# A change to a kernel

A Trainium2 kernel in raw Bass. Each change is traced through the code before it is run; then its result is given, and at the end why.

## The inputs

From the reference program:

~~~python
kernel_name = 'mk_xattn_ffn_d4_seqx_r8_6b9866'
~~~

The reference program's inputs, by name, type and shape:

~~~text
x: float32 [32, 56, 128]
ctx_512: float32 [32, 1500, 64]
L0_xattn_Wq: float32 [128, 1024]
L0_xattn_Wk: float32 [64, 1024]
L0_xattn_Wv: float32 [64, 1024]
L0_xattn_Wo: float32 [1024, 128]
L0_xattn_bo: float32 [128]
L0_ffn_Wgate: float32 [128, 8]
L0_ffn_bgate: float32 [8]
L0_ffn_W1: float32 [8, 128, 256]
L0_ffn_b1: float32 [8, 256]
L0_ffn_W2: float32 [8, 128, 256]
L0_ffn_b2: float32 [8, 256]
L0_ffn_Wg: float32 [8, 256, 256]
L0_ffn_bg: float32 [8, 256]
L0_ffn_Wl: float32 [8, 256, 256]
L0_ffn_bl: float32 [8, 256]
L0_ffn_W3: float32 [8, 256, 128]
L0_ffn_b3: float32 [8, 128]
L1_xattn_Wq: float32 [128, 128]
L1_xattn_Wkv: float32 [256, 64]
L1_xattn_Wo: float32 [128, 128]
L1_ffn_rhs: float32 [128, 128]
L2_xattn_Wq: float32 [128, 128]
L2_xattn_bq: float32 [128]
L2_xattn_Wk: float32 [64, 128]
L2_xattn_bk: float32 [128]
L2_xattn_Wv: float32 [64, 128]
L2_xattn_bv: float32 [128]
L2_xattn_Wo: float32 [128, 128]
L2_xattn_bo: float32 [128]
L2_ffn_w_freq_real: float32 [128, 128]
L2_ffn_w_freq_imag: float32 [128, 128]
L2_ffn_bias: float32 [128]
L3_xattn_ln1_g: float32 [128]
L3_xattn_ln1_b: float32 [128]
L3_xattn_ln2_g: float32 [128]
L3_xattn_ln2_b: float32 [128]
L3_xattn_a1_wq: float32 [16, 128, 32]
L3_xattn_a1_wk: float32 [16, 128, 32]
L3_xattn_a1_wv: float32 [16, 128, 32]
L3_xattn_a1_li1_w: float32 [512, 128]
L3_xattn_a1_li1_b: float32 [128]
L3_xattn_a1_lnx_g: float32 [128]
L3_xattn_a1_lnx_b: float32 [128]
L3_xattn_a1_lny_g: float32 [128]
L3_xattn_a1_lny_b: float32 [128]
L3_xattn_a1_ln3_g: float32 [128]
L3_xattn_a1_ln3_b: float32 [128]
L3_xattn_a1_li2_w: float32 [128, 512]
L3_xattn_a1_li2_b: float32 [512]
L3_xattn_a1_li3_w: float32 [512, 128]
L3_xattn_a1_li3_b: float32 [128]
L3_xattn_a2_wq: float32 [16, 128, 32]
L3_xattn_a2_wk: float32 [16, 64, 32]
L3_xattn_a2_wv: float32 [16, 64, 32]
L3_xattn_a2_li1_w: float32 [512, 128]
L3_xattn_a2_li1_b: float32 [128]
L3_xattn_a2_lnx_g: float32 [128]
L3_xattn_a2_lnx_b: float32 [128]
L3_xattn_a2_lny_g: float32 [64]
L3_xattn_a2_lny_b: float32 [64]
L3_xattn_a2_ln3_g: float32 [128]
L3_xattn_a2_ln3_b: float32 [128]
L3_xattn_a2_li2_w: float32 [128, 512]
L3_xattn_a2_li2_b: float32 [512]
L3_xattn_a2_li3_w: float32 [512, 128]
L3_xattn_a2_li3_b: float32 [128]
L3_ffn_router_w: float32 [16, 128]
L3_ffn_router_b: float32 [16]
L3_ffn_w1: float32 [512, 128]
L3_ffn_b1: float32 [512]
L3_ffn_w2: float32 [128, 512]
L3_ffn_b2: float32 [128]
~~~

## The kernel

This version passes the check below. Parts that the changes do not touch are left out, as marked.

~~~python
from contextlib import ExitStack
import concourse.bass as bass
from concourse import mybir
F32 = mybir.dt.float32
BF16 = mybir.dt.bfloat16
ALU = mybir.AluOpType
ACT = mybir.ActivationFunctionType
AX = mybir.AxisListType
B, NQ, D = 32, 56, 128
NP = B // 2
M, C = 1500, 64
KT, KP = 12, 125
H = 16
HQ = H * NQ
# ... lines 15 to 20 stand in the diff
    def __init__(self, new_sem):
        self.new_sem = new_sem
        self.q = {e: [] for e in ("pe", "act", "dve", "pool", "sp")}
        self.pending = {e: [] for e in self.q}
        self.seen = {e: {} for e in self.q}
        self.dma_count = {}
        self.stores = []
        self.era = 0
        self.start_era("in")
    def start_era(self, name):
        self.sem = {e: self.new_sem(f"{name}_{e}") for e in ("pe", "act", "dve", "pool")}
        self.count = {e: 0 for e in self.sem}
    def put(self, e, fn, *waits, sig=True):
        need = []
        if e == "pool" and self.count[e]:
            waits += ([(self.sem[e], self.count[e])],)
        for w in self.pending[e] + list(waits):
            for s, v in (w if isinstance(w, list) else [w]):
                if self.seen[e].get(s.name, 0) < v:
                    self.seen[e][s.name] = v
                    need.append((s, v))
        self.pending[e] = []
        if not sig:
            self.q[e].append((need, fn, None, 0))
            return []
        self.count[e] += 1
        self.q[e].append((need, fn, self.sem[e], 1))
        return [(self.sem[e], self.count[e])]
    def dma(self, sem, out, in_, *waits, e="sp"):
        need = []
        for w in self.pending[e] + list(waits):
            for s, v in w:
                if self.seen[e].get(s.name, 0) < v:
                    self.seen[e][s.name] = v
                    need.append((s, v))
        self.pending[e] = []
        self.dma_count[sem.name] = self.dma_count.get(sem.name, 0) + 16
        self.q[e].append((need, lambda g: g.dma_start(out, in_), sem, 16))
        return [(sem, self.dma_count[sem.name])]
    def all_done(self):
        return [(self.sem[e], self.count[e]) for e in self.sem if self.count[e]]
    def fence(self):
        done = self.all_done()
        for e in self.pending:
            self.pending[e] = self.pending[e] + [done]
# ... lines 66 to 72 left out
def build(nc, a, out):
    with ExitStack() as ctx:
        def sb(name, shape, dt=F32):
            return ctx.enter_context(nc.sbuf_tensor(name, shape, dt))
        def sem(name):
            return ctx.enter_context(nc.semaphore(name))
        P = Prog(sem)
        put = P.put
        def mm(o, l, r, start, stop, *w, sig=True):
            return put("pe", lambda g: g.matmul(o, l, r, start=start, stop=stop, skip_group_check=True), *w, sig=sig)
        def tr(o, i, idn, *w, sig=True):
            return put("pe", lambda g: g.transpose(o, i, idn), *w, sig=sig)
        def act(o, i, f, *w, bias=0.0, scale=1.0):
            return put("act", lambda g: g.activation(o, i, f, bias=bias, scale=scale), *w)
        def tt(e, o, x, y, op, *w):
            return put(e, lambda g: g.tensor_tensor(o, x, y, op), *w)
        def ts(o, x, s1, s2, op0, op1, *w, e="dve"):
            if s2 is None:
                return put(e, lambda g: g.tensor_scalar(o, x, s1, None, op0), *w)
            return put(e, lambda g: g.tensor_scalar(o, x, s1, s2, op0, op1), *w)
        def stt(o, x, s, y, op0, op1, *w):
            return put("dve", lambda g: g.scalar_tensor_tensor(out=o, in0=x, scalar=s, in1=y, op0=op0, op1=op1), *w)
        def red(o, x, op, *w, negate=False, mag=False):
            return put("dve", lambda g: g.tensor_reduce(o, x, AX.X, op, negate=negate, apply_absolute_value=mag), *w)
        def cp(e, o, x, *w):
            if e == "act":
                return act(o, x, ACT.Copy, *w)
            return put(e, lambda g: g.tensor_copy(o, x), *w)
        def zero(e, o, v=0.0):
            return put(e, lambda g: g.memset(o, v))
        ps = ctx.enter_context(nc.psum_tensor("ps", [128, 4096], F32))
        def bank(k, n=512):
            return ps[:, 512 * k:512 * k + n]
        x = sb("x", [128, NP, D])
        xn = sb("xn", [128, NP, D])
        xT = sb("xT", [128, NP * 128])
        idf = sb("idf", [128, 128])
        idb = sb("idb", [128, 128], BF16)
        one = sb("one", [128, 128])
        crow = sb("crow", [1, 128])
# ... lines 113 to 117 left out
        mhalf = sb("mhalf", [128, NP])
        small = sb("small", [128, 64])
        big = sb("big", [128, 21504])
        wa = sb("wa", [128, H * 128])
        wb = sb("wb", [128, H * 128])
        wst = sb("wst", [128, 6144])
        Qh = big[:, 0:7168].bitcast(BF16).rearrange("p (b n) -> p b n", b=HB)
        Ql = big[:, 7168:14336].bitcast(BF16).rearrange("p (b n) -> p b n", b=HB)
        O = big[:, 14336:21504].rearrange("p (b j c) -> p b j c", b=HB, j=NJ)
        cTs = sb("cTs", [128, 2 * M])
        cT = [cTs[:, M * i:M * i + M] for i in range(2)]
        cx = sb("cx", [128, 7608])
        cs = [cx[:, 750 * i:750 * i + 750].bitcast(BF16) for i in range(3)]
        chx = [cx[0:67, 2250 + 750 * i:3000 + 750 * i].bitcast(BF16) for i in range(2)]
        cn = [cx[0:KP, 3750 + 768 * i:4518 + 768 * i].rearrange("p (t c) -> p t c", t=KT) for i in range(2)]
        cnb = [cx[0:KP, 5286 + 774 * i:6060 + 774 * i].bitcast(BF16).rearrange("p (t c) -> p t c", t=KT) for i in range(3)]
# ... lines 134 to 139 stand in the diff
        rden = [sb(f"rden{i}", [128, NJ]) for i in range(2)]
        s_in = sem("s_in")
        s_w = sem("s_w")
        s_e = [sem("s_e0"), sem("s_e1")]
# ... lines 144 to 150 stand in the diff
        free = [[] for _ in range(8)]
        turn = [0]
        def take():
            k = turn[0] % 8
            turn[0] += 1
            return k, free[k]
        def evac_e(n):
            return "act" if n % 2 else "dve"
        zx = zero("dve", x[:, :, :])
        zm = zero("pool", mhalf[:, :], -0.5)
        zo = zero("pool", one[:, :], 1.0)
# ... lines 162 to 196 left out
        def tok8(t, c):
            return t[:, 512 * c:512 * c + 512].rearrange("p (b q) -> p b q", q=64)[:, :, 0:NQ]
        def q8(k):
            return bank(k, 448).rearrange("p (b q) -> p b q", q=NQ)
        def fold(n, nd, wq, wk, wv, wo, dup, ready):
# ... lines 202 to 215 left out
            for h0 in range(0, H, 4):
                k, w = take()
                for h in range(h0, h0 + 4):
                    t = mm(bank(k)[0:n, 128 * (h - h0):128 * (h - h0) + 128], wv[0:nd, h, :], wo[0:nd, h, :], True, True,
                           w, ready, sig=(h == h0 + 3))
# ... lines 221 to 223 left out
        def load_w(names, ready=[]):
            views, at, t = [], 0, []
            for name in names:
                d, h, n = a[name].shape
                v = wst[0:d, at:at + h * n].rearrange("d (h n) -> d h n", h=h)
                at += h * n
                t = P.dma(s_w, v, a[name], ready)
                views.append(v)
            return views, t
        def rows_in(names):
            at, t, o = 0, [], []
            for name in names:
                n = a[name].shape[1]
                t = P.dma(s_w, rowb[0:1, at:at + n], a[name])
                o.append(rowb[0:1, at:at + n])
                at += n
# ... lines 240 to 436 stand in the diff
            for k in range(8):
                free[k] = []
        ctxN, ctxT = a["ctxN"], a["ctxT"]
        (wq, wk, wv), tw = load_w(["L0q", "L0k", "L0v"])
        wo0 = big[0:64, 0:2048].rearrange("d (h n) -> d h n", h=H)
        P.dma(s_w, wo0, a["L0o"])
        tw = P.dma(s_w, crow[:, :], a["L0bo"])
        n = layernorm(x, xn)
# ... lines 445 to 451 stand in the diff
        tri = wst[:, 4224:4224 + 64].rearrange("p (i j) -> p i j", i=E)
        P.dma(s_w, tri, a["tri8"])
        b3 = wst[0:E, 4352:4480]
        P.dma(s_w, b3, a["b3"])
        ebias = wst[:, 4480:4480 + 64].rearrange("p (e k) -> p e k", e=E)
        tw = P.dma(s_w, ebias, a["ebias"])
        ew = [wst[:, 0:2048], wst[:, 2048:4096]]
        ew3 = [wst[:, 4608:4864], wst[:, 4864:5120]]
# ... lines 460 to 466 left out
        def rank_sel(val, nb, ne, top, tri_, sel, ready, g1, g2):
# ... lines 468 to 470 left out
            for p in range(nb):
                t1 = tt("dve", g1[:, p], vj[:, p], vi[:, p], ALU.is_ge, ready)
                t2 = tt("dve", g2[:, p], vj[:, p], vi[:, p], ALU.is_gt, ready)
                t1 = tt("dve", g1[:, p], g1[:, p], tri_, ALU.mult, t1)
                t2 = tt("dve", g1[:, p], g1[:, p], g2[:, p], ALU.max, t1, t2)
# ... lines 476 to 489 left out
        free[k] = t
        t_s = rank_sel(lg, NP, E, 2, tri, sel, t, g1, g2)
        t1 = red(small[:, 0:NP], lg, ALU.max, t)
        t1 = tt("dve", lg, lg, small[:, 0:NP].unsqueeze(2).broadcast_to([128, NP, E]), ALU.subtract, t1, t_s)
        t1 = act(lg, lg, ACT.Exp, t1)
        t1 = tt("dve", comb, lg, sel, ALU.mult, t1, t_s)
        t2 = red(small[:, 16:16 + NP], comb, ALU.add, t1)
        t2 = put("dve", lambda g: g.reciprocal(small[:, 32:32 + NP], small[:, 16:16 + NP]), t2)
        t_c = tt("dve", comb, comb, small[:, 32:32 + NP].unsqueeze(2).broadcast_to([128, NP, E]), ALU.mult, t2)
        for g4 in range(4):
            k, w = take()
            for q in range(4):
                t = tr(bank(k)[0:E, 128 * q:128 * q + 128], comb[:, 4 * g4 + q, :], idf[:, :], w, t_c, sig=(q == 3))
            free[k] = cp("act", combT[:, 512 * g4:512 * g4 + 512], bank(k)[0:E, :], t)
        t_ct = free[k]
        t_acc = {}
        for p in range(NP):
            k, w = take()
            t = mm(bank(k, 128), combT[:, 128 * p:128 * p + 128], b3, True, True, w, t_ct)
            free[k] = t_acc[p] = tt("dve", x[:, p, :], x[:, p, :], bank(k, 128), ALU.add, t)
        z1 = [big[:, 0:896], big[:, 896:1792]]
        zz = [big[:, 1792:2688], big[:, 2688:3584]]
# ... lines 512 to 517 stand in the diff
            s = e % 2
            w1 = ew[s][:, 0:256]
            w2 = ew[s][:, 256:512]
            wg = ew[s][:, 512:1024].rearrange("p (k n) -> p k n", k=2)
            wl = ew[s][:, 1024:1536].rearrange("p (k n) -> p k n", k=2)
# ... lines 523 to 528 stand in the diff
                    cols = slice(128 * f, 128 * f + 128)
                    half = slice(448 * f, 448 * f + 448)
                    k1, w = take()
                    t1 = mm(bank(k1, 448), w1[:, cols], tok8(xT, c), True, True, w, te[e])
                    k2, w = take()
                    t2 = mm(bank(k2, 448), w2[:, cols], tok8(xT, c), True, True, w)
                    free[k1] = act(z1[u][:, half], bank(k1, 448), ACT.Identity, t1, z_use[u], bias=ebias[:, e, f:f + 1])
                    free[k2] = stt(zz[u][:, half], bank(k2, 448), ebias[:, e, 2 + f:3 + f], z1[u][:, half],
                                   ALU.add, ALU.mult, t2, free[k1], z_use[u])
                    t_zf += free[k2]
                t_o = []
                for f in range(2):
                    cols = slice(128 * f, 128 * f + 128)
                    half = slice(448 * f, 448 * f + 448)
                    k1, w = take()
                    for i in range(2):
                        t1 = mm(bank(k1, 448), wg[:, i, cols], zz[u][:, 448 * i:448 * i + 448], i == 0, i == 1,
                                w, t_zf[0:i + 1], sig=(i == 1))
                    k2, w = take()
                    for i in range(2):
                        t2 = mm(bank(k2, 448), wl[:, i, cols], zz[u][:, 448 * i:448 * i + 448], i == 0, i == 1,
                                w, sig=(i == 1))
                    ta = act(sg[u][:, half], bank(k1, 448), ACT.Sigmoid, t1, o_use[u], bias=ebias[:, e, 4 + f:5 + f])
                    tb = stt(sg[u][:, half], bank(k1, 448), ebias[:, e, 4 + f:5 + f], sg[u][:, half], ALU.add, ALU.mult, ta)
# ... lines 553 to 560 left out
                for q in range(4):
                    p = 4 * c + q
                    for i in range(2):
                        t = mm(bank(k)[:, 128 * q:128 * q + 128], oo[u][:, 512 * i + 128 * q:512 * i + 128 * q + 128],
                               w3[:, i, :], i == 0, i == 1, w, t_o, sig=(i == 1))
                    if q == 3:
                        o_use[u] = t
                        te_use = t
                for q in range(4):
                    p = 4 * c + q
                    t_acc[p] = stt(x[:, p, :], bank(k)[:, 128 * q:128 * q + 128], comb[:, p, e:e + 1], x[:, p, :],
                                   ALU.mult, ALU.add, o_use[u], t_acc[p])
                    r += t_acc[p]
# ... lines 574 to 579 stand in the diff
        tw = P.dma(s_w, wo1, a["L1o"])
        t0 = zero("pool", crow[:, :])
        n = layernorm(x, xn)
# ... lines 583 to 589 stand in the diff
        qf = big[:, 0:2048].rearrange("p (b d) -> p b d", b=NP)
        xq = big[:, 2048:3072].bitcast(BF16)
        rq = wst[:, 128:256]
        rqb = wst[:, 256:320].bitcast(BF16)
        dg = wst[:, 384:512]
        rsb = wst[:, 512:640]
        amax = small[:, 0:17]
        scl = small[:, 17:34]
        inv = small[:, 34:51]
        t1 = red(amax[:, 0:NP], xn[:, :, :], ALU.max, sum(n, []), mag=True)
        t2 = red(amax[:, 16:17], rT, ALU.max, tw, mag=True)
        t = ts(scl, amax, 1e-12, 1.0 / 127.0, ALU.max, ALU.mult, t1, t2)
# ... lines 602 to 612 left out
        free[k] = t_r
# ... lines 614 to 617 left out
        free[k] = t_b
# ... lines 619 to 624 left out
        (wq, wk, wv), tw = load_w(["L2q", "L2k", "L2v"])
# ... lines 626 to 629 left out
        (bo2,), tw = rows_in(["L2bo"])
        n = layernorm(x, xn)
        transpose_all(xn, n, (xT, None, None))
        fold(64, 8, wq, wk, wv, wo2, True, tw)
        k, w = take()
        for h in range(H):
            for r in range(2):
                t = mm(bank(k)[64 * r:64 * r + 64, h:h + 1], wk[0:8, h, :], bqv[:, 0, h:h + 1], True, True, w, tw)
        qbias = small[:, 0:H]
        free[k] = cp("dve", qbias, bank(k, H), t)
        k, w = take()
        mm(bank(k, 128)[0:1], one[0:1, 0:1], bo2, True, False, w, sig=False)
        for h in range(H):
# ... lines 643 to 649 stand in the diff
        P.dma(s_w, wf, a["wfreq"])
        tw = P.dma(s_w, crow[:, :], a["L2bias"])
        n = layernorm(x, xn)
        t_x = transpose_all(xn, n, (xT, None, None))
        tq = wst[:, 640:896].rearrange("p (k n) -> p k n", k=2)
        mat = wst[:, 896:1024]
        cosm, sinm, nsin = dft[:, 0, :], dft[:, 1, :], dft[:, 2, :]
        k, w = take()
        mm(bank(k, 128), wf[:, 0, :], cosm, True, False, w, tw)
        mm(bank(k, 128), wf[:, 1, :], sinm, False, True)
        mm(bank(k)[:, 128:256], wf[:, 0, :], sinm, True, False)
        nw = ts(wst[:, 1024:1152], wf[:, 1, :], -1.0, None, ALU.mult, None, tw)
        t = mm(bank(k)[:, 128:256], wst[:, 1024:1152], cosm, False, True, nw)
        t = ts(tq, bank(k, 256).rearrange("p (k n) -> p k n", k=2), 1.0 / 128.0, None, ALU.mult, None, t)
        free[k] = t
        k, w = take()
        mm(bank(k, 128), tq[:, 0, :], cosm, True, False, w, t)
        t = mm(bank(k, 128), tq[:, 1, :], sinm, False, True)
        free[k] = t_m = cp("act", mat, bank(k, 128), t)
        for p in range(NP):
            k, w = take()
# ... lines 671 to 718 stand in the diff
        xn2 = sb("xn2", [128, NP, D])
        load_v("L3vec", vec[:, :])
        gb = cx[:, 2048:2816].rearrange("p (k n) -> p k n", k=6)
        tw = load_v("L3bc", gb)
        Lx = cx[:, 0:2048].rearrange("p (b d) -> p b d", b=NP)
        yb = xn
        yTt = cTs[:, 0:2048]
        def affine(buf, g, b, ready):
            done = []
            for p in range(NP):
                t = tt("pool", buf[:, p, :], buf[:, p, :], g, ALU.mult, ready[p], tw)
                done.append(tt("pool", buf[:, p, :], buf[:, p, :], b, ALU.add, t))
            return done
        def mlp(src, dst, v0, l2, l3, brow, twm):
# ... lines 733 to 735 left out
            zs = [zero("pool", h) for h in hid]
# ... lines 737 to 755 left out
        (wq, wk, wv), _ = load_w(["a1q", "a1k", "a1v"])
        woa = big[0:32, 0:2048].rearrange("d (h n) -> d h n", h=H)
        P.dma(s_w, woa, a["a1o"])
        (a1b1, a1b3, a2b1, a2b3), tw = rows_in(["a1b1", "a1b3", "a2b1", "a2b3"])
# ... lines 760 to 774 left out
        tw = P.dma(s_w, maskt, a["mask"])
# ... lines 776 to 780 left out
        OT = [big[:, 17024 + 2048 * i:17024 + 2048 * i + 2048].rearrange("c (h q) -> c h q", h=H) for i in range(2)]
        zs = [zero("pool", o) for o in OT]
        OT_use = [[], []]
        for b0 in range(0, B, HB):
# ... lines 785 to 852 left out
        tw = P.dma(s_w, l3, a["a1l3"])
# ... lines 854 to 857 left out
        layer("L3f")
        (wq, wk, wv), tw = load_w(["a2q", "a2k", "a2v"])
        woa = big[0:32, 0:2048].rearrange("d (h n) -> d h n", h=H)
        tw = P.dma(s_w, woa, a["a2o"])
        n = layernorm(Lx, xn2)
        n = affine(xn2, gb[:, 4, :], gb[:, 5, :], n)
        P.fence()
        for p in range(NP):
            tt("pool", x[:, p, :], x[:, p, :], xn2[:, p, :], ALU.add)
        cp("act", crow[:, :], a2b1)
        n = layernorm(xn2, xn)
# ... lines 869 to 875 stand in the diff
        tw = P.dma(s_w, l3, a["a2l3"])
        for p in range(NP):
            t = tt("pool", x[:, p, :], x[:, p, :], xn2[:, p, :], ALU.add)
        P.pending["dve"].append(t)
        mlp(xn2, x, 12, l2, l3, a2b3, tw)
        layer("L4")
        rw = wst[:, 0:16]
        P.dma(s_w, rw, a["routerT"])
        f1 = wst[:, 128:640].rearrange("p (m n) -> p m n", m=4)
        P.dma(s_w, f1, a["w1T"])
        f2 = wst[:, 640:1152].rearrange("p (m n) -> p m n", m=4)
# ... lines 887 to 895 left out
        tw = P.dma(s_w, rbr, a["routerb"])
# ... lines 897 to 909 left out
        free[k] = t
# ... lines 911 to 926 left out
        zs = [zero("pool", h) for h in hid]
# ... lines 928 to 984 left out
    def rows(w, d):
        return w.reshape(H, d, w.shape[1]).transpose(1, 0, 2)
# ... lines 987 to 1026 left out
    zero = np.zeros(128, np.float32)
# ... lines 1028 to 1057 left out
~~~

## The check

Each version is built for the chip and then run in the instruction-level simulator with its race detector on. The run must end, and the outputs must be finite and agree with the reference within bounds. A version can fail by a data race, a semaphore race, a deadlock, NaN or inf, wrong values, a read of memory that it has not written, or a refusal by the build. The simulator fills memory that was never written with NaN and refuses most reads of bytes that still belong to an earlier tile.

## Change 1, to the kernel above

~~~diff
--- before.py
+++ after.py
@@ -15,6 +15,7 @@
 NJ = HQ // 128
 HB = 16
 EPS = 1e-5
+ACT_J = ()
 E, F = 8, 256
 RND = 12582912.0
 class Prog:
@@ -134,6 +135,8 @@
         pf = [wst[:, HQ * i:HQ * i + HQ] for i in range(3)]
         pl = [wst[:, 2688 + 448 * i:3136 + 448 * i].bitcast(BF16) for i in range(3)]
         raw = [wst[:, 4032 + 903 * i:4935 + 903 * i].rearrange("p (j c) -> p j c", j=NJ) for i in range(2)]
+        mb = cTs
+        mf = cTs
         mx = [sb(f"mx{i}", [128, NJ, 3]) for i in range(2)]
         nm = [sb(f"nm{i}", [128, 3, NJ]) for i in range(2)]
         m3 = [sb(f"m3{i}", [128, NJ, 3], BF16) for i in range(2)]
@@ -144,7 +147,8 @@
         s_cT = [sem("s_cT0"), sem("s_cT1")]
         s_cn = [sem("s_cn0"), sem("s_cn1")]
         s_sT = [sem("s_sT0"), sem("s_sT1")]
-        s_sn = [sem("s_sn0"), sem("s_sn1")]
+        s_sn = [sem("s_sn0"), sem("s_sn1"), sem("s_sn2")]
+        s_bc = sem("s_bc")
         s_out = sem("s_out")
         yT = nc.dram_tensor("ynT", [B, C, M], F32).ap()
         yN = nc.dram_tensor("ynN", [B, KP, KT * C], F32).ap()
@@ -240,197 +244,231 @@
             return o, t
         wbv = wb[:, :].rearrange("p (h n) -> p h n", h=H)
         wav = wa[:, :].rearrange("p (h n) -> p h n", h=H)
-        def cross(name, scale, srcN, srcT, qsrc, add_to, bias=None):
-            def project(b0):
-                for c in range(HB // 8):
-                    for h in range(H):
-                        k, w = take()
-                        t = mm(bank(k, 448), wav[:, h, :], tok8(qsrc, b0 // 8 + c), True, True, w)
-                        o = slice(8 * c, 8 * c + 8), slice(NQ * h, NQ * h + NQ)
-                        bq = 0.0 if bias is None else bias[:, h:h + 1]
-                        t1 = act(Qh[:, o[0], o[1]], q8(k), ACT.Identity, t, bias=bq)
-                        bl = 0.0 if bias is None else bias[0:64, h:h + 1]
-                        t2 = stt(Ql[0:64, o[0], o[1]], q8(k)[0:64], bl, Qh[0:64, o[0], o[1]],
-                                 ALU.add, ALU.subtract, t, t1)
-                        free[k] = t1 + t2
-            def attend(b0):
-                cT_free, cn_free = [[], []], [[], []]
-                cs_use, chx_use = [[], [], []], [[], []]
-                cnb_use = [[], [], []]
-                t_cT, t_cn, t_cs, t_cl, t_chx, t_cnb, t_cnl = {}, {}, {}, {}, {}, {}, {}
-                s1_free = [[], []]
-                s2_free = [[], [], []]
-                n1, n2 = [0], [0]
-                t_max, t_nm, t_m3, t_rows = {}, {}, {}, {}
-                pf_free = [[], [], []]
-                t_exp, t_pl, t_pv = {}, {}, {}
-                pv_free = []
-                raw_free = [[], []]
-                def load(k):
-                    s = k % 2
-                    P.dma(s_cT[s], cT[s][0:64, :], srcT[b0 + k], cT_free[s])
-                    t_cT[k] = P.dma(s_cT[s], cT[s][64:128, :], srcT[b0 + k], cT_free[s])
-                    t_cn[k] = P.dma(s_cn[s], cn[s][:, :, :].rearrange("p t c -> p (t c)"), srcN[b0 + k], cn_free[s])
-                def cast_a(k):
-                    s, u = k % 2, k % 3
-                    t_cs[k] = act(cs[u], cT[s], ACT.Copy, t_cT[k], cs_use[u])
-                    t_cl[k] = tt("pool", cs[u][64:128, :], cT[s][64:128, :], cs[u][64:128, :], ALU.subtract, t_cs[k])
-                def cast_b(k):
-                    s = k % 2
-                    t_chx[k] = act(chx[s][0:64, :], cT[s][0:64, :], ACT.Copy, t_cT[k], chx_use[s])
-                    cT_free[s] = t_chx[k] + t_cl[k]
-                def cast_c(k):
-                    s, u = k % 2, k % 3
-                    t_cnb[k] = act(cnb[u][:, :, 0:C], cn[s][:, :, :], ACT.Copy, t_cn[k], cnb_use[u])
-                    t_cnl[k] = tt("pool", cnb[u][:, :, C + 1:], cn[s][:, :, :], cnb[u][:, :, 0:C], ALU.subtract, t_cnb[k])
-                    cn_free[s] = t_cnl[k]
-                def chunk(k, n):
-                    j, c = n // 3, n % 3
-                    s = n1[0] % 2
-                    n1[0] += 1
-                    t = mm(bank(s, 500), Qh[:, k, 128 * j:128 * j + 128], cs[k % 3][:, 500 * c:500 * c + 500], True, True,
-                           s1_free[s], t_cl[k])
-                    s1_free[s] = t_max[k] = red(mx[k % 2][:, j, c:c + 1], bank(s, 500), ALU.max, t)
-                def maxima(k):
-                    s = k % 2
-                    q = nm[s]
-                    t = red(q[:, 0, :], mx[s][:, :, :], ALU.max, t_max[k], t_m3.get(k - 2, []), negate=True)
-                    for n in range(3):
-                        t = put("pool", lambda g, n=n: g.tensor_copy(m3[s][:, :, n], q[:, n, :]), t, t_rows.get(k - 2, []))
-                        if n < 2:
-                            t = tt("pool", q[:, n + 1, :], q[:, n, :], m3[s][:, :, n], ALU.subtract, t)
-                    t_m3[k] = t
-                def rows(k):
-                    done = []
-                    for j0, j1 in ((0, 4), (4, NJ)):
-                        s = n2[0] % 3
-                        n2[0] += 1
-                        for j in range(j0, j1):
-                            t = mm(bank(2 + s)[64:67, 128 * (j - j0):128 * (j - j0) + 128], m3[k % 2][:, j, :], idb[:, :],
-                                   True, True, s2_free[s], t_m3[k], sig=(j == j1 - 1))
-                        s2_free[s] = cp("act", Ql[64:67, k, 128 * j0:128 * j1], bank(2 + s)[64:67, 0:128 * (j1 - j0)], t)
-                        done += s2_free[s]
-                        t_rows[k] = t
-                    return done
-                t_neg = {}
-                def scores(T):
-                    k, t = divmod(T, KT)
-                    u, r = k % 3, T % 3
-                    done = []
-                    for hf in range(2):
-                        s = n2[0] % 3
-                        n2[0] += 1
-                        cols = slice(448 * hf, 448 * hf + 448)
-                        keys = slice(KP * t, KP * t + KP)
-                        mm(bank(2 + s, 448)[0:KP], cs[u][:, keys], Qh[:, k, cols], True, False,
-                           s2_free[s], t_cl[k], sig=False)
-                        w = mm(bank(2 + s, 448)[0:KP], chx[k % 2][:, keys], Ql[0:67, k, cols], False, True, t_neg[k], t_chx[k])
-                        if t == KT - 1:
-                            cs_use[u] = chx_use[k % 2] = w
-                        s2_free[s] = act(pf[r][0:KP, cols], bank(2 + s, 448)[0:KP], ACT.Exp, w, pf_free[r], scale=scale)
-                        done += s2_free[s]
-                    t_exp[T] = done
-                def rest(T):
-                    r = T % 3
-                    t_pl[T] = tt("dve", pl[r][0:KP, :], pf[r][0:KP, :], pf[r][0:KP, :].bitcast(BF16)[:, 1::2],
-                                 ALU.subtract, t_exp[T], pf_free[r])
-                def pv(T):
-                    k, t = divmod(T, KT)
-                    u, r = k % 3, T % 3
-                    ph = pf[r][0:KP, :].bitcast(BF16)[:, 1::2]
-                    for j in range(NJ):
-                        o = bank(5 + j // 3)
-                        at = 129 * (j % 3)
-                        cols = slice(128 * j, 128 * j + 128)
-                        mm(o[:, at:at + 129], ph[:, cols], cnb[u][:, t, :], t == 0 and j % 3 == 0, False,
-                           pv_free, t_pl[T], t_cnl[k], sig=False)
-                        w = mm(o[:, at:at + 65], pl[r][0:KP, cols], cnb[u][:, t, 0:65], False, t == KT - 1,
-                               sig=(j == NJ - 1))
-                    pf_free[r] = w
-                    t_pv[T] = w
-                    if t == KT - 1:
-                        cnb_use[u] = w
-                def finish(k):
-                    s = k % 2
-                    done = []
-                    for g in range(3):
-                        n = min(3, NJ - 3 * g)
-                        done += cp("act", raw[s][:, 3 * g:3 * g + n, :].rearrange("p j c -> p (j c)"),
-                                   bank(5 + g, 129 * n), t_pv[KT * k + KT - 1], raw_free[s])
-                    pv_free[:] = done
-                    t = put("dve", lambda g: g.reciprocal(rden[s][:, :], raw[s][:, :, C]), done, raw_free[s])
-                    t1 = tt("pool", O[:, k, :, :], raw[s][:, :, 0:C], raw[s][:, :, C + 1:], ALU.add, done)
-                    t2 = tt("pool", O[:, k, :, :], O[:, k, :, :], rden[s][:, :].unsqueeze(2).broadcast_to([128, NJ, C]),
-                            ALU.mult, t, t1)
-                    raw_free[s] = t2
-                for T in range(-26, KT * HB + 3):
-                    for k in range(HB):
-                        if T == KT * k - 26:
-                            load(k)
-                        if T == KT * k - 23:
-                            cast_a(k)
-                        if T == KT * k - 10:
-                            cast_b(k)
-                        if T == KT * k - 19:
-                            cast_c(k)
-                        if T == KT * k - 3:
-                            maxima(k)
-                        if T == KT * k - 2:
-                            t_neg[k] = rows(k)
-                        if T == KT * k + KT + 2:
-                            finish(k)
-                    if 0 <= T < KT * HB:
-                        scores(T)
-                    for k in range(HB):
-                        for n in range(21):
-                            if T == KT * k - 16 + n * KT // 21:
-                                chunk(k, n)
-                    if 0 <= T - 1 < KT * HB:
-                        rest(T - 1)
-                    if 0 <= T - 2 < KT * HB:
-                        pv(T - 2)
-            def gather(b0):
-                oT = [wst[0:64, 0:2048], wst[0:64, 2048:4096]]
-                zs = [zero("pool", o) for o in oT]
-                o_free = [[], []]
-                n = 0
-                for pp in range(HB // 2):
-                    ob = oT[pp % 2].rearrange("c (h q) -> c h q", h=H)
-                    t_o = []
-                    for r in range(2):
-                        ka = 2 * (n % 3)
-                        n += 1
-                        w = free[ka] + free[ka + 1]
-                        for j in range(NJ):
-                            t = tr(ps[0:64, 512 * ka + 128 * j:512 * ka + 128 * j + 128], O[:, 2 * pp + r, j, :], idf[:, :],
-                                   w, sig=(j == NJ - 1))
-                        e = evac_e(r)
-                        t_o += cp(e, ob[:, :, 64 * r:64 * r + NQ],
-                                  ps[0:64, 512 * ka:512 * ka + HQ].rearrange("c (h q) -> c h q", h=H),
-                                  t, zs[pp % 2], o_free[pp % 2])
-                        free[ka] = free[ka + 1] = t_o
-                    k = 6 + pp % 2
-                    p = b0 // 2 + pp
-                    mm(bank(k, 128), one[0:1, :], crow[0:1, :], True, False, free[k], sig=False)
-                    for h in range(H):
-                        t = mm(bank(k, 128), ob[:, h, :], wbv[0:64, h, :], False, h == H - 1, t_o, sig=(h == H - 1))
-                    o_free[pp % 2] = t
-                    free[k] = tt("dve", add_to[:, p, :], add_to[:, p, :], bank(k, 128), ALU.add, t)
+        def cross(scale, srcN, srcT, qsrc, add_to, bias=None):
             for k in range(3):
                 if k < 2:
                     zero("pool", chx[k][64:67, :], 1.0)
                 zero("pool", cnb[k][:, :, C:C + 1], 1.0)
-            for b0 in range(0, B, HB):
-                project(b0)
-                P.fence()
-                attend(b0)
-                P.fence()
-                for k in range(8):
-                    free[k] = []
-                gather(b0)
-                P.fence()
-                for k in range(8):
-                    free[k] = []
+            ob = xn[0:64, :, :].rearrange("c p d -> c (p d)").rearrange("c (h q) -> c h q", h=H)
+            t_ob = zero("pool", ob)
+            def project_mm(c, h, k, w):
+                return mm(bank(k, 448), wav[:, h, :], tok8(qsrc, c), True, True, w)
+            def project_split(c, h, k, t, w):
+                at = 8 * (c % 2)
+                o = slice(at, at + 8), slice(NQ * h, NQ * h + NQ)
+                bq = 0.0 if bias is None else bias[:, h:h + 1]
+                t1 = act(Qh[:, o[0], o[1]], q8(k), ACT.Identity, t, w, bias=bq)
+                bl = 0.0 if bias is None else bias[0:64, h:h + 1]
+                t2 = stt(Ql[0:64, o[0], o[1]], q8(k)[0:64], bl, Qh[0:64, o[0], o[1]],
+                         ALU.add, ALU.subtract, t, t1, w)
+                return t1 + t2
+            t_proj = {}
+            for h in range(H):
+                k, w = take()
+                t_proj[0] = free[k] = project_split(0, h, k, project_mm(0, h, k, w), [])
+            P.fence()
+            for k in range(8):
+                free[k] = []
+            cT_free, cn_free = [[], []], [[], []]
+            cs_use, chx_use, cnb_use = [[], [], []], [[], []], [[], [], []]
+            t_cT, t_cn, t_cs, t_cl, t_chx, t_cnb, t_cnl = {}, {}, {}, {}, {}, {}, {}
+            s1_free, s2_free = [[], []], [[], [], []]
+            n1, n2 = [0], [0]
+            t_max, t_m3, t_rows, t_neg = {}, {}, {}, {}
+            pf_free = [[], [], []]
+            t_exp, t_pl, t_pv, t_last, t_fin, t_gone = {}, {}, {}, {}, {}, {}
+            pv_free = []
+            raw_free = [[], []]
+            def load(k):
+                s = k % 2
+                P.dma(s_cT[s], cT[s][0:64, :], srcT[k], cT_free[s])
+                t_cT[k] = P.dma(s_cT[s], cT[s][64:128, :], srcT[k], cT_free[s])
+                t_cn[k] = P.dma(s_cn[s], cn[s].rearrange("p t c -> p (t c)"), srcN[k], cn_free[s])
+            def cast_a(k):
+                s, u = k % 2, k % 3
+                t_cs[k] = act(cs[u], cT[s], ACT.Copy, t_cT[k], cs_use[u])
+                t_cl[k] = tt("pool", cs[u][64:128, :], cT[s][64:128, :], cs[u][64:128, :], ALU.subtract, t_cs[k])
+            def cast_b(k):
+                s = k % 2
+                t_chx[k] = act(chx[s][0:64, :], cT[s][0:64, :], ACT.Copy, t_cT[k], chx_use[s])
+                cT_free[s] = t_chx[k] + t_cl[k]
+            def cast_c(k):
+                s, u = k % 2, k % 3
+                t_cnb[k] = act(cnb[u][:, :, 0:C], cn[s], ACT.Copy, t_cn[k], cnb_use[u])
+                t_cnl[k] = tt("pool", cnb[u][:, :, C + 1:], cn[s], cnb[u][:, :, 0:C], ALU.subtract, t_cnb[k])
+                cn_free[s] = t_cnl[k]
+            def chunk(k, n):
+                j, c = n // 3, n % 3
+                s = n1[0] % 2
+                n1[0] += 1
+                t = mm(bank(s, 500), Qh[:, k % HB, 128 * j:128 * j + 128], cs[k % 3][:, 500 * c:500 * c + 500], True, True,
+                       s1_free[s], t_cl[k], t_proj[k // 8])
+                if j in ACT_J:
+                    s1_free[s] = act(mb[:, c, :], bank(s, 500), ACT.Copy, t, mb_free)
+                    if c == 2:
+                        ta = tt("dve", mf[:, :, 0:250], mb[:, :, 0:250], mb[:, :, 250:500], ALU.max, s1_free[s], mf_free)
+                        mb_free[:] = ta
+                        tb = tt("dve", mf[:, :, 250:376], mf[:, :, 0:126], mf[:, :, 124:250], ALU.max, ta)
+                        t_max[k] = red(mx[k % 2][:, j, :], mf[:, :, 250:376], ALU.max, tb)
+                        mf_free[:] = t_max[k]
+                else:
+                    s1_free[s] = t_max[k] = red(mx[k % 2][:, j, c:c + 1], bank(s, 500), ALU.max, t)
+            mb_free, mf_free = [], []
+            def maxima(k):
+                s = k % 2
+                q = nm[s]
+                t = red(q[:, 0, :], mx[s][:, :, :], ALU.max, t_max[k], t_m3.get(k - 2, []), negate=True)
+                for n in range(3):
+                    t = put("pool", lambda g, n=n: g.tensor_copy(m3[s][:, :, n], q[:, n, :]), t, t_rows.get(k - 2, []))
+                    if n < 2:
+                        t = tt("pool", q[:, n + 1, :], q[:, n, :], m3[s][:, :, n], ALU.subtract, t)
+                t_m3[k] = t
+            def rows(k):
+                done = []
+                for j0, j1 in ((0, 4), (4, NJ)):
+                    s = n2[0] % 3
+                    n2[0] += 1
+                    for j in range(j0, j1):
+                        t = mm(bank(2 + s)[64:67, 128 * (j - j0):128 * (j - j0) + 128], m3[k % 2][:, j, :], idb[:, :],
+                               True, True, s2_free[s], t_m3[k], sig=(j == j1 - 1))
+                    s2_free[s] = cp("act", Ql[64:67, k % HB, 128 * j0:128 * j1], bank(2 + s)[64:67, 0:128 * (j1 - j0)],
+                                    t, t_last.get(k - HB, []))
+                    done += s2_free[s]
+                    t_rows[k] = t
+                t_neg[k] = done
+            def scores(T):
+                k, t = divmod(T, KT)
+                u, r = k % 3, T % 3
+                done = []
+                for hf in range(2):
+                    s = n2[0] % 3
+                    n2[0] += 1
+                    cols = slice(448 * hf, 448 * hf + 448)
+                    keys = slice(KP * t, KP * t + KP)
+                    mm(bank(2 + s, 448)[0:KP], cs[u][:, keys], Qh[:, k % HB, cols], True, False,
+                       s2_free[s], t_cl[k], t_proj[k // 8], sig=False)
+                    w = mm(bank(2 + s, 448)[0:KP], chx[k % 2][:, keys], Ql[0:67, k % HB, cols], False, True,
+                           t_neg[k], t_chx[k])
+                    if t == KT - 1:
+                        cs_use[u] = chx_use[k % 2] = t_last[k] = w
+                    s2_free[s] = act(pf[r][0:KP, cols], bank(2 + s, 448)[0:KP], ACT.Exp, w, pf_free[r], scale=scale)
+                    done += s2_free[s]
+                t_exp[T] = done
+            def rest(T):
+                r = T % 3
+                t_pl[T] = tt("dve", pl[r][0:KP, :], pf[r][0:KP, :], pf[r][0:KP, :].bitcast(BF16)[:, 1::2],
+                             ALU.subtract, t_exp[T], pf_free[r])
+            def pv(T):
+                k, t = divmod(T, KT)
+                u, r = k % 3, T % 3
+                ph = pf[r][0:KP, :].bitcast(BF16)[:, 1::2]
+                first = t == 0
+                for j in range(NJ):
+                    cols = slice(128 * j, 128 * j + 128)
+                    at = 2560 + 129 * j
+                    n = min(129, 3072 - at) if at < 3072 else 129
+                    mm(ps[:, at:at + n], ph[:, cols], cnb[u][:, t, 0:n], first and j == 0, False,
+                       pv_free, t_pl[T], t_cnl[k], sig=False)
+                    if n < 129:
+                        mm(ps[:, at + n:at + 129], ph[:, cols], cnb[u][:, t, n:129], first, False, sig=False)
+                    w = mm(ps[:, at:at + 65], pl[r][0:KP, cols], cnb[u][:, t, 0:65], False, t == KT - 1,
+                           sig=(j == NJ - 1))
+                pf_free[r] = w
+                t_pv[T] = w
+                if t == KT - 1:
+                    cnb_use[u] = w
+            def finish(k):
+                s = k % 2
+                done = cp("act", raw[s].rearrange("p j c -> p (j c)"), ps[:, 2560:2560 + 129 * NJ],
+                          t_pv[KT * k + KT - 1], raw_free[s])
+                pv_free[:] = done
+                t = put("dve", lambda g: g.reciprocal(rden[s][:, :], raw[s][:, :, C]), done, raw_free[s])
+                t1 = tt("pool", O[:, k % HB, :, :], raw[s][:, :, 0:C], raw[s][:, :, C + 1:], ALU.add, done,
+                        t_gone.get(k - HB, []))
+                t2 = tt("pool", O[:, k % HB, :, :], O[:, k % HB, :, :],
+                        rden[s][:, :].unsqueeze(2).broadcast_to([128, NJ, C]), ALU.mult, t, t1)
+                raw_free[s] = t_fin[k] = t2
+            def between():
+                f7 = []
+                ob_use = []
+                t_y = {}
+                for c in range(4):
+                    while c > 0 and 8 * c - 1 not in t_last:
+                        yield
+                    if c < 3:
+                        for h in range(H):
+                            t = project_mm(c + 1, h, 7, f7)
+                            yield
+                            f7 = project_split(c + 1, h, 7, t, t_last.get(8 * c - 1, []))
+                            t_proj[c + 1] = f7
+                            yield
+                    for p in range(4 * c - 4, 4 * c) if c < 3 else range(4 * c - 4, 16):
+                        if p < 0:
+                            continue
+                        t_o = []
+                        for r in range(2):
+                            k = 2 * p + r
+                            while k not in t_fin:
+                                yield
+                            for j0, j1 in ((0, 4), (4, NJ)):
+                                for j in range(j0, j1):
+                                    t = tr(bank(7)[0:64, 128 * (j - j0):128 * (j - j0) + 128], O[:, k % HB, j, :], idf[:, :],
+                                           f7, t_fin[k], sig=(j == j1 - 1))
+                                yield
+                                v = bank(7)[0:64]
+                                if j0 == 0:
+                                    parts = [(0, 9, 0, NQ, 0), (9, 10, 0, 8, 504)]
+                                else:
+                                    parts = [(9, 10, 8, NQ, 0), (10, H, 0, NQ, 48)]
+                                f7 = []
+                                for h0, h1, q0, q1, at in parts:
+                                    n = (h1 - h0) * (q1 - q0)
+                                    f7 += cp("act", ob[:, h0:h1, 64 * r + q0:64 * r + q1],
+                                             v[:, at:at + n].rearrange("c (h q) -> c h q", h=h1 - h0), t, t_ob, ob_use)
+                                t_o += f7
+                                yield
+                            t_gone[k] = t
+                        mm(bank(7, 128), one[0:1, :], crow[0:1, :], True, False, f7, sig=False)
+                        for h in range(H):
+                            t = mm(bank(7, 128), ob[:, h, :], wbv[0:64, h, :], False, h == H - 1, t_o, sig=(h == H - 1))
+                        ob_use = t
+                        yield
+                        f7 = tt("dve", add_to[:, p, :], add_to[:, p, :], bank(7, 128), ALU.add, t)
+                        yield
+            bg = between()
+            for T in range(-26, KT * B + 3):
+                for k in range(B):
+                    if T == KT * k - 26:
+                        load(k)
+                    if T == KT * k - 23:
+                        cast_a(k)
+                    if T == KT * k - 10:
+                        cast_b(k)
+                    if T == KT * k - 19:
+                        cast_c(k)
+                    if T == KT * k - 3:
+                        maxima(k)
+                    if T == KT * k - 2:
+                        rows(k)
+                    if T == KT * k + KT + 2:
+                        finish(k)
+                if 0 <= T < KT * B:
+                    scores(T)
+                for k in range(B):
+                    for n in range(21):
+                        if T == KT * k - 16 + n * KT // 21:
+                            chunk(k, n)
+                if 0 <= T - 1 < KT * B:
+                    rest(T - 1)
+                if 0 <= T - 2 < KT * B:
+                    pv(T - 2)
+                if T >= 0:
+                    next(bg, None)
+            for _ in bg:
+                pass
+            P.fence()
+            for k in range(8):
+                free[k] = []
         def layer(name):
             P.fence()
             P.start_era(name)
@@ -445,7 +483,7 @@
         transpose_all(xn, n, (xT, None, None))
         fold(64, 64, wq, wk, wv, wo0, True, tw)
         layer("L0a")
-        cross("L0", 64 ** -0.5, ctxN, ctxT, xT, x)
+        cross(64 ** -0.5, ctxN, ctxT, xT, x)
         gw = wst[:, 4096:4104]
         P.dma(s_w, gw, a["Wgate"])
         P.dma(s_w, crow[0:1, 0:E], a["bgate"])
@@ -512,6 +550,49 @@
         sg = [big[:, 3584:4480], big[:, 4480:5376]]
         oo = [big[:, 5376:6400], big[:, 6400:7424]]
         t_z = [zero("pool", o) for o in oo]
+        bcx = [wst[:, 5120:5184], wst[:, 5184:5248]]
+        P.dma(s_bc, bcx[0], a["a2lyg"])
+        t_bc = P.dma(s_bc, bcx[1], a["a2lyb"])
+        at3 = [15360 + 1600 * i for i in range(3)]
+        ns = [big[0:KP, o:o + 768].rearrange("p (t c) -> p t c", c=C) for o in at3]
+        nsq = [big[0:KP, o + 768:o + 1536].rearrange("p (t c) -> p t c", c=C) for o in at3]
+        nst = [big[0:KP, o + 1536:o + 1600].rearrange("p (k t) -> p k t", k=4)[:, :, 0:KT] for o in at3]
+        nT = [cT[i][0:64] for i in range(2)]
+        ncn_free, sn, sT, n_use = [[], []], [[], [], []], [[], []], [[], [], []]
+        t_l, t_sq, t_n = {}, {}, {}
+        def norm_load(b):
+            s = b % 2
+            t_l[b] = P.dma(s_cn[s], cn[s].rearrange("p t c -> p (t c)"), ctxN[b], ncn_free[s])
+        def norm_a(b):
+            s, u = b % 2, b % 3
+            v, q = ns[u], nst[u]
+            t = red(q[:, 0, :], cn[s], ALU.add, t_l[b], t_n.get(b - 3, []))
+            t = ts(q[:, 1, :], q[:, 0, :], -1.0 / C, None, ALU.mult, None, t)
+            t = tt("dve", v, cn[s], q[:, 1, :].unsqueeze(2).broadcast_to([KP, KT, C]), ALU.add, t, sn[u], n_use[u])
+            ncn_free[s] = t
+            t_sq[b] = act(nsq[u], v, ACT.Square, t)
+        def norm_b(b):
+            u = b % 3
+            v, q = ns[u], nst[u]
+            t = red(q[:, 2, :], nsq[u], ALU.add, t_sq[b])
+            t = ts(q[:, 2, :], q[:, 2, :], 1.0 / C, EPS, ALU.mult, ALU.add, t)
+            t = tt("pool", q[:, 3, :], q[:, 2, :], mhalf[0:KP, 0:KT], ALU.pow, t)
+            t = tt("pool", v, v, q[:, 3, :].unsqueeze(2).broadcast_to([KP, KT, C]), ALU.mult, t)
+            t = tt("pool", v, v, bcx[0][0:KP].unsqueeze(1).broadcast_to([KP, KT, C]), ALU.mult, t, t_bc)
+            t_n[b] = tt("pool", v, v, bcx[1][0:KP].unsqueeze(1).broadcast_to([KP, KT, C]), ALU.add, t)
+        def norm_c(b):
+            s, u = b % 2, b % 3
+            sn[u] = P.dma(s_sn[u], yN[b], ns[u].rearrange("p t c -> p (t c)"), t_n[b])
+            done = []
+            for g in range(3):
+                k, w = take()
+                for i in range(4):
+                    t = tr(bank(k)[0:64, KP * i:KP * i + KP], ns[u][:, 4 * g + i, :], idf[0:KP, 0:KP], w, t_n[b], sig=(i == 3))
+                free[k] = cp("act", nT[s][:, 500 * g:500 * g + 500], bank(k, 500)[0:64], t, sT[s])
+                done += free[k]
+            n_use[u] = t
+            sT[s] = P.dma(s_sT[s], yT[b], nT[s], done)
+        norm_load(0)
         z_use, o_use = [[], []], [[], []]
         step = 0
         for e in range(E):
@@ -523,6 +604,13 @@
             w3 = ew3[s].rearrange("p (k n) -> p k n", k=2)
             for c in range(4):
                 u = step % 2
+                if step + 1 < B:
+                    norm_load(step + 1)
+                norm_a(step)
+                if step >= 1:
+                    norm_b(step - 1)
+                if step >= 2:
+                    norm_c(step - 2)
                 step += 1
                 t_zf = []
                 for f in range(2):
@@ -574,6 +662,10 @@
                 free[k] = r
             if e + 2 < E:
                 te[e + 2] = load_e(e + 2, te_use)
+        norm_b(B - 1)
+        norm_c(B - 2)
+        norm_c(B - 1)
+        stored = sum(sn + sT, [])
         layer("L1a")
         (wq, wk, wv), tw = load_w(["L1q", "L1k", "L1v"])
         wo1 = big[0:8, 0:2048].rearrange("d (h n) -> d h n", h=H)
@@ -583,7 +675,7 @@
         transpose_all(xn, n, (xT, None, None))
         fold(64, 8, wq, wk, wv, wo1, True, tw)
         layer("L1b")
-        cross("L1", 8 ** -0.5, ctxN, ctxT, xT, x)
+        cross(8 ** -0.5, ctxN, ctxT, xT, x)
         rT = wst[:, 0:128]
         tw = P.dma(s_w, rT, a["rhsT"])
         n = layernorm(x, xn)
@@ -643,7 +735,7 @@
             t = mm(bank(k, 128)[0:1], bqv[:, 1, h:h + 1], wo2[:, h, :], False, h == H - 1)
         free[k] = cp("dve", crow[:, :], bank(k, 128)[0:1], t)
         layer("L2b")
-        cross("L2", 8 ** -0.5, ctxN, ctxT, xT, x, bias=qbias)
+        cross(8 ** -0.5, ctxN, ctxT, xT, x, bias=qbias)
         dft = wst[:, 0:384].rearrange("p (k n) -> p k n", k=3)
         P.dma(s_w, dft, a["dft"])
         wf = wst[:, 384:640].rearrange("p (k n) -> p k n", k=2)
@@ -671,48 +763,8 @@
             mm(bank(k, 128), one[0:1, :], crow[:, :], True, False, w, tw, sig=False)
             t = mm(bank(k, 128), xT[:, 128 * p:128 * p + 128], mat, False, True, t_x, t_m)
             free[k] = tt("dve", x[:, p, :], x[:, p, :], bank(k, 128), ALU.add, t)
-        layer("L3n")
-        bc = wst[:, 0:256].rearrange("p (k c) -> p k c", k=4)[:, 0:2, :]
-        bcx = [wst[:, 0:64], wst[:, 64:128]]
-        P.dma(s_w, bcx[0], a["a2lyg"])
-        tw = P.dma(s_w, bcx[1], a["a2lyb"])
-        ns = [big[0:KP, 4096 * i:4096 * i + 768].rearrange("p (t c) -> p t c", c=C) for i in range(2)]
-        nsq = [big[0:KP, 4096 * i + 768:4096 * i + 1536].rearrange("p (t c) -> p t c", c=C) for i in range(2)]
-        nT = [big[0:64, 4096 * i + 1536:4096 * i + 1536 + M] for i in range(2)]
-        nst = [big[0:KP, 4096 * i + 3072:4096 * i + 3072 + 64].rearrange("p (k t) -> p k t", k=4)[:, :, 0:KT] for i in range(2)]
-        cn_free, sn, sT, n_use = [[], []], [[], []], [[], []], [[], []]
-        for k in range(8):
-            free[k] = []
-        mh12 = mhalf[0:KP, 0:KT]
-        for b in range(B):
-            s = b % 2
-            t_l = P.dma(s_cn[s], cn[s][:, :, :].rearrange("p t c -> p (t c)"), ctxN[b], cn_free[s])
-            v, v2, q = ns[s], nsq[s], nst[s]
-            t = red(q[:, 0, :], cn[s][:, :, :], ALU.add, t_l)
-            t = ts(q[:, 1, :], q[:, 0, :], -1.0 / C, None, ALU.mult, None, t)
-            t_v = tt("dve", v, cn[s][:, :, :], q[:, 1, :].unsqueeze(2).broadcast_to([KP, KT, C]), ALU.add, t, sn[s], n_use[s])
-            cn_free[s] = t_v
-            t = act(v2, v, ACT.Square, t_v)
-            t = red(q[:, 2, :], v2, ALU.add, t)
-            t = ts(q[:, 2, :], q[:, 2, :], 1.0 / C, EPS, ALU.mult, ALU.add, t)
-            t = tt("pool", q[:, 3, :], q[:, 2, :], mh12, ALU.pow, t)
-            t = tt("pool", v, v, q[:, 3, :].unsqueeze(2).broadcast_to([KP, KT, C]), ALU.mult, t)
-            t = tt("pool", v, v, bcx[0][0:KP].unsqueeze(1).broadcast_to([KP, KT, C]), ALU.mult, t, tw)
-            t = tt("pool", v, v, bcx[1][0:KP].unsqueeze(1).broadcast_to([KP, KT, C]), ALU.add, t)
-            sn[s] = P.dma(s_sn[s], yN[b], v.rearrange("p t c -> p (t c)"), t)
-            kb = 4 * s
-            for i in range(KT):
-                o = ps[0:64, 512 * kb + 512 * (i // 4) + KP * (i % 4):512 * kb + 512 * (i // 4) + KP * (i % 4) + KP]
-                t_t = tr(o, v[:, i, :], idf[0:KP, 0:KP], t, free[kb], sig=(i == KT - 1))
-            n_use[s] = t_t
-            src = ps[0:64, 512 * kb:512 * kb + 1536].rearrange("c (g n) -> c g n", g=3)[:, :, 0:500]
-            free[kb] = cp("act", nT[s].rearrange("c (g n) -> c g n", g=3), src, t_t, sT[s])
-            sT[s] = P.dma(s_sT[s], yT[b], nT[s], free[kb])
-        stored = sum(sn + sT, [])
-        P.stores = stored
         layer("L3a")
-        for e in ("sp", "act", "pool", "dve"):
-            P.pending[e].append(stored)
+        P.pending["sp"].append(stored)
         def load_v(name, tile):
             return P.dma(s_w, tile, a[name])
         vec = sb("vec", [128, 32])
@@ -869,7 +921,7 @@
         transpose_all(xn, n, (xT, vec[:, 10:11], vec[:, 11:12]))
         fold(64, 32, wq, wk, wv, woa, True, tw)
         layer("L3h")
-        cross("L3", 32 ** -0.5, yN, yT, xT, xn2)
+        cross(32 ** -0.5, yN, yT, xT, xn2)
         l2 = wst[:, 0:512].rearrange("p (m n) -> p m n", m=4)
         l3 = wst[:, 512:1024].rearrange("p (m n) -> p m n", m=4)
         P.dma(s_w, l2, a["a2l2"])
~~~

### Trace

1. Hunks in order.
- `ACT_J = ()`, with `mb`/`mf` named over `cTs`.
- `s_sn` gains a third semaphore and `s_bc` is new.
- `cross` is rewritten: all 32 batches run in one stream. `Qh`, `Ql` and `O` become rings of 16, PV is packed into banks 5 and 6, and a generator `between` does projection and gather in bank 7 with `ob` in `xn`.
- Call sites lose the name argument.
- The context normalisation (old `L3n`) moves into the expert loop, using `big` 15360..20160, `cn`, `cTs`, `wst` 5120..5248, `s_cn`, `s_sn`, `s_sT`.
- `L3n` is removed. `stored` is now pended only on `sp`, at `L3a`.

2. Packed PV. NJ = 7, so `at = 2560 + 129 * j` runs over 2560, 2689, 2818, 2947, 3076, 3205, 3334, ending at 3463. Only j = 3 crosses 3072, where n = 125 and four columns go to bank 6. Bank 5 gets its start at `first and j == 0`. Bank 6 gets it from the four-column matmul with `first`, before j = 4. The low-part matmul at j = 3 covers 2947..3012, inside bank 5. By the Trainium skill's PSUM page, a starting matmul clears bits over the whole bank it writes, and later ones overwrite where bits are clear. Both banks are therefore opened exactly once per batch. `finish` copies 903 columns after `t_pv`, and the next batch's first matmul waits `pv_free`. Sound.

3. Is the projection ring ahead of its readers? At c = 0, block 1 is written to slots 8..15 during T = 0..31, while `chunk(8, 0)` comes at T = 80. At c = 1 the generator idles until `t_last[7]` exists at T = 95, then projects block 2 into slots 0..7 by about T = 127; `chunk(16, 0)` is at T = 176. At c = 2 it waits for `t_last[15]` at T = 191 and finishes near 223, before T = 272. The splits wait `t_last.get(8 * c - 1, [])`, and PE completes in order, so older chunks are covered. `rows` waits `t_last.get(k - HB, [])` for partitions 64..66. No slot is overwritten early.

4. Does `finish(k)` for k ≥ 16 find `t_gone[k - 16]`? One pair takes ten yields. Pairs 0..3 occupy about T = 127..167; `finish(16)` is at T = 206. Pairs 4..7 occupy about T = 223..263; `finish(24)` is at T = 302. The last pair needs `t_fin[31]`, set at T = 386, the last trip, and `for _ in bg` drains the rest. The lookup always finds a token.

5. Bank 7 and `ob`. Four transposes give 512 columns: nine heads of 56 make 504, plus 8 of head 9. The second half has 384 = 48 + 6·56, matching `parts`. Every bank 7 writer waits the previous `f7`; the copies wait `t_ob` and `ob_use`. The padding columns 56..63 and 120..127 are zeroed. `xn` is free inside `cross`, since the query is `xT` and the target is `x` or `xn2`; each call follows a `layer` fence. The printed next uses refill it with `layernorm`; the lines after L0's cross are left out.

6. Normalisation inside the expert loop. At step s the calls are load(s+1), a(s), b(s−1), c(s−2). `norm_a(3)` reuses u = 0: `sn[0]` and `n_use[0]` were set by `norm_c(0)` at step 2, so they exist. `ncn_free` for load(s+1) was set by a(s−1). `nsq[u]` is rewritten after a later DVE count than its old reader. `nT[s]` waits `sT[s]`, set by `norm_c(b - 2)`. `t_bc` waits for both `s_bc` transfers. Within the loop all holds. Whether hidden router buffers overlap `big` 15360..20160 or `wst` 5120..5248 is not printed.

7. What follows the tail? After the loop: `norm_b(B - 1)`, `norm_c(B - 2)`, `norm_c(B - 1)`, `stored = sum(sn + sT, [])`, then `layer("L1a")`. `norm_c(31)` issues the store of `yT[31]` from `nT[1]` = `cT[1][0:64]`, and of `yN[31]` from `ns[1]` = `big` 16960..17728. `norm_c(30)` does the same with `cT[0][0:64]` and `big` 15360..16128. These transfers read SBUF until `s_sT` and `s_sn` reach their totals. Who waits on those values before the bytes are rewritten?

8. `layer` calls `P.fence`, whose `all_done` lists only `self.sem`: pe, act, dve, pool. DMA semaphores are not in it. `stored` is pended only at `P.pending["sp"].append(stored)` after `layer("L3a")`, past the L1 and L2 crosses. In L1's `cross`, `cT_free` is `[[], []]`, so `load(0)` issues `P.dma(s_cT[0], cT[0][0:64, :], srcT[0], cT_free[s])` with nothing about `s_sT[0]`, and `load(1)` likewise over `cT[1]`. The loads write the bytes the last stores read.

9. Could the shared `sp` queue supply the order? The Trainium skill's DMA page says a later descriptor's completion on one queue shows an earlier one finished reading, but also that nothing orders transfers across the 16 engines and that the author's ordering is the completion semaphore. That could excuse store-then-load on `cTs` at best, engine by engine. The second case involves a compute engine: `O` slot k is `big` 14336 + 448k, so slots 2..4 overlap 15360..16128 and slots 5..7 overlap 16960..17728. In L1, `finish(2)` has Pool write `O[:, 2]`. Its waits are `done` (ACT), `t_gone.get(-14, [])`, which is empty, and its own count. None derives from `s_sn[0]` in batch 30.

10. Is there an indirect path? Final increments of `s_sn` and `s_sT` have no other printed consumer: the intermediate ones were waited by `norm_a` and `norm_c`, the last ones by nothing until L3a. The old code put `stored` on `sp`, `act`, `pool` and `dve` at `L3a`, right after the stores; of that cover only `sp` is left. Lines 66 to 72 are left out and could matter only if they add a DMA wait to the fence, but `fence` as printed has none.

11. Remaining places. `ACT_J` is empty, so the three-index use of `mb` never runs. At L3h the loads of `yN`/`yT` issue from `sp` after its wait on `stored`, so the DRAM read is ordered. One era fewer offsets the two added semaphores.

12. Weighing: ring arithmetic, PSUM starts and generator timing hold. The one fault is the missing wait on the last normalisation stores before L1 reuses `cTs` and `O`, unordered on every schedule though far apart in time. The forecast is a data race reported at the L1 cross; doubt remains over how strictly the detector treats a long-finished store.

Verdict before the run: it fails with a data race (chance of passing: 39 in 100).

### Result

The version passed the check.

## Why change 1 passed

A near version failed with a semaphore race:

~~~text
SemaphoreRace: PE (I-12103) waits for semaphore $105 s_w >= 160, which can be met by SP (I-260) (incremented it to 96), SP (I-261) (incremented it to 112), SP (I-262) (incremented it to 128), SP (I-263) (incremented it to 144), SP (I-264) (incremented it to 160) and also by SP (I-262) (incremented it to 128), SP (I-263) (incremented it to 144), SP (I-264) (incremented it to 160), SP (I-269) (incremented it to 176), SP (I-270) (incremented it to 192): on hardware the wait may pass after either.
~~~

From that version to this one:

~~~diff
--- before.py
+++ after.py
@@ -149,4 +149,5 @@
         s_sT = [sem("s_sT0"), sem("s_sT1")]
         s_sn = [sem("s_sn0"), sem("s_sn1"), sem("s_sn2")]
+        s_bc = sem("s_bc")
         s_out = sem("s_out")
         yT = nc.dram_tensor("ynT", [B, C, M], F32).ap()
@@ -551,6 +552,6 @@
         t_z = [zero("pool", o) for o in oo]
         bcx = [wst[:, 5120:5184], wst[:, 5184:5248]]
-        P.dma(s_w, bcx[0], a["a2lyg"])
-        t_bc = P.dma(s_w, bcx[1], a["a2lyb"])
+        P.dma(s_bc, bcx[0], a["a2lyg"])
+        t_bc = P.dma(s_bc, bcx[1], a["a2lyb"])
         at3 = [15360 + 1600 * i for i in range(3)]
         ns = [big[0:KP, o:o + 768].rearrange("p (t c) -> p t c", c=C) for o in at3]
~~~

The easiest place to break was the sharing of a DMA semaphore by the two new `bcx` loads. They sit on the sp queue with no wait argument, so sp can issue them while the gating loads are in flight.

In the near version they used `s_w`. The printed `s_w` loads number five before the gate (three in `load_w`, `wo0`, `crow`: 80). Then `gw`, `bgate`, `tri`, `b3` and `ebias` carry it to 96, 112, 128, 144, 160, matching I-260 to I-264. I-269 and I-270, to 176 and 192, are then the `bcx` pair: moving those two loads to another semaphore is the only difference between the versions, and it removes the race. PE's wait for 160 could pass on tri, b3, ebias plus that pair, with `gw` and `bgate` missing.

Here `P.dma(s_bc, bcx[0], ...)` and `t_bc = P.dma(s_bc, bcx[1], ...)` are the only users of `s_bc`, and the only value waited for is its full 32, so no other increment can meet that wait, and the pair can no longer count toward PE's 160. The message shows the rule; the DMA page gives its ground: transfers in flight sharing a semaphore can fill each other's count.

The other reused semaphores are chained: `norm_load` waits `ncn_free`, the `nT` copy waits `sT[s]`, and each later store on `s_sn[u]`, three batches on, follows `norm_a`'s wait on `sn[u]`.

On a chip. No chip run of this version is shown, and a pass in the simulator leaves that open.

The trace in hindsight. Step 9 went wrong. It assumed Pool's write of `O[:, 2]` has no path from the last stores: "None derives from `s_sn[0]`". But `done` follows `t_pv`, which follows `t_cl`, then `t_cs`, then `t_cT`, the completion of `cT` loads issued on sp after those stores. The DMA page, which the step cited, says a later descriptor's completion in one queue of an engine shows an earlier one finished reading. By its rule for k, 64-partition loads use 16 engines and the 125-partition store 5, the lowest-numbered ones. So the read-before-overwrite order has a likely basis; no message names it, and the passing version keeps these lines. Step 10 looked only for direct waits. Step 12 then called the missing wait a fault "unordered on every schedule" and forecast a data race; the run reported none.

Step 9 also miscounted: slot 4 starts at 16128, so only slots 2 and 3 meet 15360..16128.

Step 6 closed `t_bc` in a sentence, without asking why `s_bc` exists. Totalling `s_w` to 160 against the unwaited `bcx` loads would have shown the real risk.

To carry over. When a change adds loads with no wait to a DMA queue, total the semaphore they raise and check, for each earlier wait on it, that the new loads are ordered after that wait or after the increments it counts. Before calling a store's source overwritten too soon, follow the waits through later loads on the same queue.
